# A change to a kernel

A Trainium2 kernel in Tile for eight cores. Each change is traced through the code before it is run; then its result is given, and at the end why.

## The inputs

From the reference program:

~~~python
kernel_name = 'mk_cond_seq_d2_seqx_r4_29cc88'
~~~

The reference program's inputs, by name, type and shape, before any split over the cores:

~~~text
x: bfloat16 [2, 1024, 288]
cond_1152: bfloat16 [2, 288]
L0_cond_P: bfloat16 [288, 64]
L0_cond_W: bfloat16 [2016, 288]
L0_cond_b: bfloat16 [2016]
L1_cond_qkv_w: bfloat16 [288, 864]
L1_cond_qkv_b: bfloat16 [864]
L1_cond_proj_w: bfloat16 [288, 288]
L1_cond_proj_b: bfloat16 [288]
L1_cond_fc1_w: bfloat16 [288, 1152]
L1_cond_fc1_b: bfloat16 [1152]
L1_cond_fc2_w: bfloat16 [1152, 288]
L1_cond_fc2_b: bfloat16 [288]
L1_cond_ada_w: bfloat16 [288, 1728]
L1_cond_ada_b: bfloat16 [1728]
~~~

## The kernel

This version passes the check below. Parts that the changes do not touch are left out, as marked.

~~~python
import numpy as np
from concourse import mybir
import concourse.bass as bass
F32 = mybir.dt.float32
BF = mybir.dt.bfloat16
FH = mybir.dt.float16
FR = mybir.dt.float32r
OP = mybir.AluOpType
AF = mybir.ActivationFunctionType
AX = mybir.AxisListType
NSQ = 3
N_CHOL = 4
N_FAST = 7
N_SWEEP = 10
ADA = (0, 480, 960, 1248)
BIG = 2.0 ** 100
SHIFT = 20.0
SCALE = 18 ** -0.5
LN_SET = "natural_log_exp_and_others"
GELU_SET = "gelu_and_others"
FLIM = 6 * 128 - 0.5
def input_shard_spec():
    return {"x": ("core_a", None, None), "cond_1152": ("core_a", None)}
def _pack(parts, dtype=np.float32):
    off, cols = {}, 0
    for k, v in parts.items():
        off[k] = (cols, v.shape[0], v.shape[1])
        cols += v.shape[1]
    arr = np.zeros((max(v.shape[0] for v in parts.values()), cols), np.float32)
    for k, v in parts.items():
        o, r, w = off[k]
        arr[:r, o:o + w] = v
    return arr, off
def _consts():
    i = np.arange(64)
    eye = np.eye(64)
    up = (i[None, :] > i[:, None]).astype(np.float64)
    a = {"i3": 3.0 * eye, "im3": -3.0 * eye, "ident": eye, "negI": -eye, "mchol": -(up + 0.5 * eye),
         "negM1": -up, "mhI": -0.5 * eye, "i5": 5.0 * eye}
    iu, ju = np.triu_indices(64, 1)
    st = np.concatenate([eye, eye], 0)
    sel = np.zeros((128, 4))
    sel[np.arange(4) * 32, np.arange(4)] = 1.0
    b = {"stk": st, "nstk": -st, "sel": sel}
    p = np.arange(128)
    perm1 = np.zeros((128, 128))
    r8, q, s = p // 16, (p // 4) % 4, p % 4
    perm1[p, q * 32 + s * 8 + r8] = 1.0
    permo = np.zeros((128, 128))
    g, h, t4 = p // 64, (p // 4) % 16, p % 4
    permo[p, h * 8 + g * 4 + t4] = 1.0
    mq = np.zeros((128, 64))
    mk = np.zeros((128, 64))
    tt = np.arange(64) % 4
    for qq in range(4):
# ... lines 56 to 59 left out
        mk[32 * qq + 4] = -BIG
    c = {"identb": np.eye(128), "perm1": perm1,
         "permo": permo, "mq": mq, "mk": mk}
    n = np.arange(64)
    hot = np.stack([iu.reshape(126, 16, 1) == n, ju.reshape(126, 16, 1) == n], 1).astype(np.float16)
    return _pack(a), _pack(b), _pack(c), hot.reshape(126, 2048)
def kernel(tc, ins, outs):
    import ml_dtypes
    nc = tc.nc
    V, S, G, T = nc.vector, nc.scalar, nc.gpsimd, nc.tensor
# ... lines 70 to 76 left out
    with tc.sbuf_pool(name="sb", bufs=1) as sp, tc.sbuf_pool(name="wk", bufs=3) as wk, \
            tc.psum_pool(name="pp", bufs=1) as pp:
        def ps(tag, shape, dt=F32, bufs=1):
            return pp.tile(list(shape), dt, tag=tag, name=tag + "t", bufs=bufs)
        def small(shape, dt=F32):
            return pp.tile(list(shape), dt, tag="s", name="st", bufs=2)
# ... lines 83 to 85 left out
        Pt = sp.tile([96, 3, 64], BF, name="Pt")
        dma(Pt[:], ins["L0_cond_P"][:, :].rearrange("(c p) d -> p c d", p=96))
        ca = sp.tile([64, a_arr.shape[1]], F32, name="ca")
        dma2(ca[:], adram[:, :])
        cc_ = sp.tile([96, 3], BF, name="cc_")
        dma(cc_[:], ins["cond_1152"][0, :].rearrange("(c p) -> p c", p=96))
        cstc = sp.tile([128, c_arr.shape[1]], BF, name="cstc")
        dma2(cstc[:], cdram[:, :])
        cb = sp.tile([128, b_arr.shape[1]], F32, name="cb")
# ... lines 95 to 98 left out
        xA = sp.tile([128, 2, 288], BF, name="xA")
        dma(xA[:], x0.rearrange("(j k p) f -> j p k f", j=4, k=2)[bass.ds(j, 1)].rearrange("o p k f -> (o p) k f"))
        Wt = sp.tile([126, 16, 288], BF, name="Wt")
        wsrc = ins["L0_cond_W"][:, :].rearrange("(p i) f -> p i f", i=16)
        dma(Wt[:, 0:8, :], wsrc[:, 0:8, :])
        aw = sp.tile([96, 3, 1728], BF, name="aw")
# ... lines 105 to 107 left out
        ab = sp.tile([1, 1728], BF, name="ab")
        dma(ab[:], ins["L1_cond_ada_b"][:].unsqueeze(0))
        dma(Wt[:, 8:16, :], wsrc[:, 8:16, :])
        bt = sp.tile([126, 16], BF, name="bt")
        dma(bt[:], ins["L0_cond_b"][:].rearrange("(p i) -> p i", i=16))
        W16 = sp.tile([96, 3, 896], FH, name="W16")
        G.memset(W16[:, :, 864:896], 0.0)
        mIJ = sp.tile([126, 2, 16, 64], FH, name="mIJ")
        dma(mIJ[:].rearrange("p a i n -> p (a i n)"), hdram[:, :])
        qkb = sp.tile([65, 864], BF, name="qkb")
        dma(qkb[64:65, :], ins["L1_cond_qkv_b"][:].unsqueeze(0))
        xB = sp.tile([128, 2, 288], BF, name="xB")
        xbv = x0.rearrange("(h j rh t) f -> j rh h t f", h=16, j=4, rh=2, t=8)
        for rh in range(2):
            dma(xB[:, rh, :], xbv[bass.ds(j, 1), rh].rearrange("o h t f -> (o h) t f"))
        pw = sp.tile([96, 3, 288], BF, name="pw")
        dma(pw[:], ins["L1_cond_proj_w"][:, :].rearrange("(c p) n -> p c n", p=96))
        rows = sp.tile([1, 2, 288], BF, name="rows")
        dma(rows[:, 0, :], ins["L1_cond_proj_b"][:].unsqueeze(0))
        dma(rows[:, 1, :], ins["L1_cond_fc2_b"][:].unsqueeze(0))
        f2 = sp.tile([128, 9, 288], BF, name="f2")
        dma(f2[:], ins["L1_cond_fc2_w"][:, :].rearrange("(m p) n -> p m n", p=128))
        f1 = sp.tile([97, 3, 1152], BF, name="f1")
        dma(f1[0:96], ins["L1_cond_fc1_w"][:, :].rearrange("(c p) n -> p c n", p=96))
        dma(f1[96:97, 2, :], ins["L1_cond_fc1_b"][:].unsqueeze(0))
        def CA(name):
            o, r, w = a_off[name]
            return ca[0:r, o:o + w]
        def CC(name):
            o, r, w = c_off[name]
            return cstc[0:r, o:o + w]
        cbr = sp.tile([128, 132], FR, name="cbr")
        stk, nstk = cbr[:, 0:64], cbr[:, 64:128]
        sel = sp.tile([128, 4], FH, name="sel")
        selb = sp.tile([128, 2, 128], FH, name="selb")
        identb, perm1, permo = CC("identb"), CC("perm1"), CC("permo")
        mq, mk = CC("mq"), CC("mk")
        ident64 = CA("ident")
        def const(val, name, shape=(128, 1), dt=F32, eng=V):
            t_ = sp.tile(list(shape), dt, name=name)
            eng.memset(t_[:], val)
            return t_
        car = sp.tile([64, 4, 64], FR, name="car")
        i3r, im3r, identr, negIr = (car[:, k, :] for k in range(4))
        sil = sp.tile([126, 288], F32, name="sil")
        dg = sp.tile([96, 3, 96], FR, name="dg")
        onesb = const(1.0, "onesb", (128, 128), BF)
        onesr = sp.tile([96, 128], FR, name="onesr")
# ... lines 156 to 163 left out
        def tl(shape, dt, name):
            if name not in cache:
                cache[name] = sp.tile(list(shape), dt, name=name)
            return cache[name]
# ... lines 168 to 172 left out
        Tq = sp.tile([65, 896], FH, name="Tq")
        G.memset(Tq[:, 864:896], 0.0)
        d0 = sp.tile([64, 65], F32, name="d0")
        dn = d0[:, 64:65]
        XT = sp.tile([64, 64], F32, name="XT")
        XTb = sp.tile([64, 64], FH, name="XTb")
        PTf = sp.tile([64, 64], F32, name="PTf")
        dcol = sp.tile([64, 1], F32, name="dcol")
        adT = sp.tile([96, 18], F32, name="adT")
        EXT = sp.tile([64, 1153], FH, name="EXT")
        G0 = sp.tile([64, 1153], FH, name="G0")
        RTI = sp.tile([64, 64], F32, name="RTI")
        xAT = sp.tile([96, 3, 256], BF, name="xAT")
        xBT = sp.tile([96, 3, 256], BF, name="xBT")
        xcT = sp.tile([96, 3, 256], FH, name="xcT")
        sumx = sp.tile([128, 320], F32, name="sumx")
        msq = sp.tile([128, 320], F32, name="msq")
        zt = sp.tile([64, 512], FH, name="zt")
        gate = sp.tile([128, 2, 288], F32, name="gate")
        grow = sp.tile([1, 2, 288], BF, name="grow")
        S.copy(car[:].rearrange("p a b -> p (a b)"), ca[:, 0:256])
        def chain():
            P2 = sp.tile([96, 3, 64], BF, name="P2")
            V.tensor_tensor(P2[:], Pt[:], Pt[:], OP.mult)
            g = small([64, 64])
            for c in range(3):
                T.matmul(g[:], Pt[:, c, :], Pt[:, c, :], start=(c == 0), stop=(c == 2))
            gn = small([64, 65])
            for c in range(3):
# ... lines 202 to 207 left out
            Gn = tl([64, 64], F32, "Gn")
            V.scalar_tensor_tensor(Gn[:], g[:], dn, d0[:, 0:64], OP.mult, OP.mult)
            mch, im3 = CA("mchol"), CA("im3")
            St_ = sp.tile([64, 64], FR, name="St_")
            V.tensor_tensor(St_[:], Gn[:], im3, OP.add)
            TX = wk.tile([64, 128], FR, name="TX")
# ... lines 214 to 216 left out
            for it in range(N_CHOL):
                FT = wk.tile([64, 64], FR, name="FT")
                V.tensor_tensor(FT[:], St, mch, OP.mult)
                if it < N_CHOL - 1:
                    if it > 0:
                        Smt = wk.tile([64, 64], FR, name="Sm")
                        V.tensor_copy(Smt[:], St)
                        Sm = Smt[:]
                        TXn = wk.tile([64, 128], FR, name="TX")
                        V.tensor_copy(TXn[:, 64:128], sp2[:, 64:128])
                        TX = TXn
                    tp = small([64, 64])
                    T.matmul(tp[:], i3r, FT[:], start=True, stop=False)
                    T.matmul(tp[:], Sm, FT[:], start=False, stop=True)
                    sp2 = small([64, 128])
                    T.matmul(sp2[:, 0:64], im3r, identr, start=True, stop=False, skip_group_check=True)
                    yield 0.13, 0.11, 0
                    V.tensor_copy(TX[:, 0:64], tp[:])
                    T.matmul(sp2[:], FT[:], TX[:], start=False, stop=True, skip_group_check=True)
                    St = sp2[:, 0:64]
                    yield (0.4, 0.11, 0.06) if it < N_CHOL - 2 else (0.27, 0.06, 0)
                else:
                    TX = wk.tile([64, 128], FR, name="TX")
# ... lines 240 to 243 left out
            XT0 = sp.tile([64, 64], F32, name="XT0")
# ... lines 245 to 251 left out
            YX = sp.tile([64, 128], F32, name="YX")
# ... lines 253 to 260 left out
            V.tensor_copy(XT[:], xt[:])
            G.tensor_copy(XTb[:], XT[:])
            done.add("xt")
            q1 = small([64, 128])
# ... lines 265 to 268 left out
            QQ = tl([64, 128], F32, "QQ")
            V.scalar_tensor_tensor(QQ[:, 0:64], q1[:, 0:64], 0.5, CA("mhI"), OP.mult, OP.add)
            V.tensor_scalar(QQ[:, 64:128], q1[:, 64:128], 0.5, None, OP.mult)
            QQr = sp.tile([64, 128], FR, name="QQr")
# ... lines 273 to 277 left out
            for it in range(N_SWEEP + 1):
# ... lines 279 to 282 left out
                mp = wk.tile([64, 1], F32, name="mp")
                junk = wk.tile([64, 64], F32, name="junk")
# ... lines 285 to 287 left out
                uh = wk.tile([64, 1], F32, name="uh")
                V.scalar_tensor_tensor(uh[:], mp[:], -0.5, mp[:], OP.is_ge, OP.add)
                Uo = wk.tile([64, 64], dt_, name="Uo" + "er"[fast])
                V.tensor_tensor(Uo[:], rs[:, 0:64], negM1, OP.mult)
                rec = wk.tile([64, 1], F32, name="rec")
                V.reciprocal(rec[:], uh[:])
                LT = wk.tile([64, 64], dt_, name="LT" + "er"[fast])
# ... lines 295 to 298 left out
                if it + 1 < N_SWEEP:
                    rsn = small([64, 128])
                    nf = it + 1 < N_FAST
                    T.matmul(rsn[:], negIr if nf else negI, QQr[:] if nf else QQ[:], start=True, stop=False)
            V.tensor_scalar(dcol[:], mp[:], -0.5, 2.0, OP.is_ge, OP.mult)
            V.tensor_scalar(dcol[:], dcol[:], -1.0, None, OP.add)
            mpe = tl([64, 1], F32, "mpe")
            G.tensor_copy(mpe[:], mp[:])
            rse = tl([64, 128], F32, "rse")
            S.copy(rse[:], rs[:])
        def D(pe=0.0, ops=(), tags="", hold=False, dep=True):
            return pe, [(o[0], float(o[1:])) for o in ops], tags, hold, dep
        zrs, xcfs, done = [], [], set()
        def wait(*names):
            return names
        def th_p():
            yield D(0.3, ["A.2", "A.38"], "M")
            ptp = ps("M", (64, 288), BF)
            for c in range(3):
                T.transpose(ptp[:, 96 * c:96 * c + 96], Pt[:, c, :], identb[0:96, 0:96])
            S.activation(PTf[:], ptp[:, 0:64], AF.Copy, scale=dn)
            S.activation(EXT[:, 864:1152], ptp[:], AF.Copy, scale=dn)
            yield D(0.2, ["A.1", "G.5"], "E")
            pmp = ps("E", (96, 65))
            for c in range(3):
                T.matmul(pmp[:, 0:64], onesb[0:96, 0:96], Pt[:, c, :], start=(c == 0), stop=(c == 2))
            pm = sp.tile([96, 64], F32, name="pm")
            S.activation(pm[:], pmp[:, 0:64], AF.Copy, scale=1.0 / 288)
            G.tensor_tensor(Pc[:], Pt[:], pm[:].unsqueeze(1).broadcast_to([96, 3, 64]), OP.subtract)
            yield D(0.2, ["A.14"], "E")
            cs = ps("E", (64, 1))
            for c in range(3):
                T.matmul(cs[:], Pt[:, c, :], onesb[0:96, 0:1], start=(c == 0), stop=(c == 2))
            S.activation(EXT[:, 1152:1153], cs[:], AF.Copy, scale=dn)
        Pc = sp.tile([96, 3, 64], F32, name="Pc")
        sc = sp.tile([96, 3, 3], F32, name="sc")
        cTb = sp.tile([96, 3], BF, name="cTb")
        cT = sc[:, 2, :]
        vI = sp.tile([126, 16, 64], FH, name="vI")
        vt = sp.tile([126, 16], F32, name="vt")
        VD = (1, 3, 5, 7, 9, 11, 13, 15)
        VP = (0, 2, 4, 6, 8, 10, 12, 14)
        def th_s():
# ... lines 342 to 346 left out
            yield D(0, ["D.37"])
            V.tensor_tensor(dg[:], identb[0:96, 0:96].unsqueeze(1).broadcast_to([96, 3, 96]), cT.unsqueeze(2).broadcast_to([96, 3, 96]), OP.mult)
            yield D(0.26, ["A.3"], "K")
            sib = ps("K", (126, 288))
# ... lines 351 to 353 left out
        def th_dve():
            yield wait("sil")
            for i in VD:
                yield D(0, ["D.37"], dep=False)
                pv = wk.tile([126, 288], BF, name="pv")
                V.scalar_tensor_tensor(pv[:], Wt[:, i, :], 1.0, sil[:], OP.mult, OP.mult, accum_out=vt[:, i:i + 1])
            done.add("vd")
        def th_pool():
            yield wait("sil")
            for i in VP:
                yield D(0, ["G.7", "A.43"], dep=(i == VP[-1]))
                pr = wk.tile([126, 288], F32, name="pr")
                G.tensor_tensor(pr[:], Wt[:, i, :], sil[:], OP.mult)
                pj_ = wk.tile([126, 288], BF, name="pj_")
                S.activation(pj_[:], pr[:], AF.Copy, accum_out=vt[:, i:i + 1])
            done.add("vp")
        def th_e():
            yield wait("vd", "vp")
            yield D(0, ["G.23"])
            G.tensor_copy(cbr[:], cb[:])
# ... lines 374 to 376 left out
            for k in range(2):
                q4 = slice(4 * k, 4 * k + 4)
                yield D(0, ["G.57"], dep=False)
                G.tensor_tensor(vI[:, q4, :], mIJ[:, 0, q4, :], vt[:, q4].unsqueeze(2).broadcast_to([126, 4, 64]), OP.mult)
            yield wait("vi")
            yield D(0.22, [], "E", True, False)
            Aps = ps("E", (128, 64))
# ... lines 384 to 396 left out
            B1 = sp.tile([64, 64], FR, name="B1")
# ... lines 398 to 401 left out
            B2 = sp.tile([64, 64], FR, name="B2")
# ... lines 403 to 407 left out
            B3 = sp.tile([64, 64], FR, name="B3")
            B4 = tl([64, 64], FR, "B4")
            B4s = sp.tile([64, 64], FR, name="B4s")
# ... lines 411 to 413 left out
            pl = sp.tile([64, 4, 64], FR, name="pl")
# ... lines 415 to 425 left out
            eos = sp.tile([64, 128], F32, name="eos")
            S.copy(eos[:], eo[:])
            RR = wk.tile([64, 2, 64], FR, name="RR")
            G.tensor_tensor(RR[:, 0, :], eos[:, 0:64], eos[:, 64:128], OP.add)
            G.tensor_tensor(RR[:, 1, :], eos[:, 0:64], eos[:, 64:128], OP.subtract)
            for k in range(NSQ):
# ... lines 432 to 436 left out
                if k < NSQ - 1:
                    RR = wk.tile([64, 2, 64], FR, name="RR")
# ... lines 439 to 442 left out
        def th_vi():
            yield wait("vt")
            for k in range(4):
                yield D(0, ["A.28"])
                for i in (8 + 2 * k, 9 + 2 * k):
                    S.activation(vI[:, i, :], mIJ[:, 0, i, :], AF.Copy, scale=vt[:, i:i + 1])
            done.add("vi")
        xsq = sp.tile([96, 3, 256], BF, name="xsq")
        def sums(src, dst):
            sm = ps("M", (128, 320))
            for c in range(3):
                if c:
                    yield D(0.27, ["A.32"] if c == 2 else [], "M", c < 2, c == 2)
                for q in range(4):
                    T.matmul(sm[32 * q:32 * q + 32, 0:64], onesb[0:96, 0:32], src[:, c, 64 * q:64 * q + 64],
                             start=(c == 0), stop=False, skip_group_check=True)
                T.matmul(sm[:, 64:320], onesb[0:96, 0:128], src[:, c, :], start=False, stop=(c == 2), skip_group_check=True)
            S.activation(dst[:], sm[:], AF.Copy, scale=1.0 / 288)
        def th_x():
            yield D(0.22, ["A.26"], "Q", True, False)
            tp = ps("Q", (96, 4, 256))
            for c in range(3):
                for k in range(2):
                    T.matmul(tp[:, 2 * c % 3, :].rearrange("p (q k n) -> p k q n", q=4, k=2)[:, k], xA[:, k, 96 * c:96 * c + 96], perm1, start=True, stop=True)
                S.copy(xAT[:, c, :], tp[:, 2 * c % 3, :])
                if c < 2:
                    yield D(0.22, ["A.26"], "Q", c < 1, True)
            done.add("xat")
            yield D(0.27, [], "M", True, False)
            yield from sums(xAT, sumx)
            xcf = sp.tile([96, 3, 256], F32, name="xcf")
            for c in range(3):
                yield D(0, ["D.34"] if c == 1 else ["G.65"], dep=(c == 2))
                (V if c == 1 else G).tensor_tensor(xcf[:, c, :], xAT[:, c, :], sumx[0:96, 64:320], OP.subtract)
            xcfs.append(xcf)
            done.add("xc")
        def th_z():
            yield wait("xat")
            yield D(0.22, [], "Q", True, False)
            zp = ps("Q", (64, 256))
            for c in range(3):
                if c:
                    yield D(0.22, ["A.36"] if c == 2 else [], "Q", c < 2, c == 2)
                T.matmul(zp[:], Pt[:, c, :], xAT[:, c, :], start=(c == 0), stop=(c == 2))
            zr = sp.tile([64, 256], FH, name="zr")
            S.activation(zr[:], zp[:], AF.Copy, scale=dn)
            zrs.append(zr)
            done.add("zr")
        def th_sq():
            yield wait("xct")
            for c in range(3):
                yield D(0, ["A.26"])
                S.activation(xsq[:, c, :], xAT[:, c, :], AF.Square)
            yield D(0.27, [], "M", True, False)
            yield from sums(xsq, msq)
            done.add("sq")
        shc = sp.tile([96, 3], F32, name="shc")
        adr = sp.tile([128, 480], FH, name="adr")
        def th_a():
            yield wait("c")
            yield D(0, ["A.1"])
            S.copy(sel[:], cb[:, 128:132])
            ar = ps("E", (128, 480))
            for c in range(4):
                for hf in range(2):
                    end = c == 3 and hf == 1
                    yield D(0.27, ["A.5"] if end else [], "E", not end, end)
                    for n in range(4):
                        lhs = cTb[:, c:c + 1].broadcast_to([96, 32]) if c < 3 else onesb[0:1, 0:32]
                        c0 = ADA[n] + 240 * hf
                        rhs = aw[:, c, c0:c0 + 240] if c < 3 else ab[:, c0:c0 + 240]
                        T.matmul(ar[32 * n:32 * n + 32, 240 * hf:240 * hf + 240], lhs, rhs, start=(c == 0 and hf == 0), stop=(c == 3),
                                 skip_group_check=True)
            S.copy(adr[:], ar[:])
            done.add("adr")
            yield wait("xc")
            ks = (3, 4, 5, 0, 1, 2, 9, 10, 11, 12, 13, 14)
            yield D(0.6, ["A1.4"], "M")
            ac_ = ps("M", (96, 18, 2))
            for k in ks:
                n = k // 5 if k < 13 else 3
                c0 = 96 * k - ADA[n]
                T.matmul(ac_[:, k, :], adr[:, c0:c0 + 96], sel[:, n:n + 1].broadcast_to([128, 2]),
                         start=True, stop=True, skip_group_check=True)
            one = onesf[0:96]
# ... lines 528 to 532 left out
            S.activation(adT[:, 12:15], ac_[:, 12:15, 0], AF.Identity, bias=one)
            done.add("xct")
            yield D(0, ["G.6"])
            Pcm = sp.tile([96, 3, 65], FH, name="Pcm")
            G.tensor_tensor(Pcm[:, :, 0:64], Pc[:], adT[:, 3:6].unsqueeze(2).broadcast_to([96, 3, 64]), OP.mult)
            G.tensor_copy(Pcm[:, :, 64], adT[:, 0:3])
            for a in range(3):
# ... lines 540 to 545 left out
                yield D(0.25, ["A.68"], "M", False, False)
                T.matmul(pwp[:], identb[64:65, 0:65], qkb[64:65, 288 * a:288 * a + 288], start=False, stop=True)
                S.activation(EXT[:, 288 * a:288 * a + 288], pwp[0:64, :], AF.Copy, scale=dn)
                S.copy(Tq[64:65, 288 * a:288 * a + 288], pwp[64:65, :])
                done.add("ext%d" % a)
            done.add("a")
        def th_g():
            yield wait("xt", "zr")
            yield D(0.21, ["A.26"], "M")
            z2 = ps("M", (64, 256))
            T.matmul(z2[:], XTb[:], zrs[0][:], start=True, stop=True)
            S.copy(zt[:, 0:256], z2[:])
            for o, w in ((1152, 1), (864, 288), (0, 288), (288, 288), (576, 288)):
                if o < 864:
                    yield wait("ext%d" % (o // 288))
                yield D(0.02 + 0.24 * w / 288, ["A.37"], "M")
                xe = ps("M", (64, 288))
                T.matmul(xe[:, 0:w], XTb[:], EXT[:, o:o + w], start=True, stop=True)
                S.copy(G0[:, o:o + w], xe[:, 0:w])
            done.add("g")
        accs = [None] * 3
        def th_acc(a):
            yield wait(*(["xct", "sil", "zr"] + ["e", "a", "g", "gate", "sq"] * (a == 2)))
            for h in range(16):
                yield D(0.08, [], ("Q", "K", "EM")[a], True, False)
                if h == 0:
                    accs[a] = [ps("QK"[a], (128, 1024))[:]] if a < 2 else [ps("E", (128, 512))[:], ps("M", (128, 512))[:]]
                o = 18 * (16 * a + h)
                d = accs[a][0][:, 64 * h:64 * h + 64] if a < 2 else accs[a][h // 8][:, 64 * (h % 8):64 * (h % 8) + 64]
                for c in range(3):
                    if c:
# ... lines 577 to 580 left out
        def th_gate():
            yield wait("adr")
            for k, n, c0 in ((0, 1, 576), (1, 3, 1440)):
                yield D(0, ["G.3"])
                G.tensor_copy(selb[:, k, :], cb[:, 128 + n:129 + n].broadcast_to([128, 128]))
                yield D(0.24, ["A.37"], "E")
                gp = ps("E", (128, 288))
                T.matmul(gp[:], selb[:, k, :], adr[:, c0 - ADA[n]:c0 - ADA[n] + 288], start=True, stop=True)
                S.copy(gate[:, k, :], gp[:])
            done.add("gate")
        def th_fold():
            yield wait("gate", "e")
            yield D(0, ["G1.8"])
            G.tensor_tensor(pw[:], pw[:], gate[0:96, 0:1, :].broadcast_to([96, 3, 288]), OP.mult)
            yield D(0, ["G1.2"])
            G.tensor_tensor(grow[:], rows[:], gate[0:1], OP.mult)
            for m in range(0, 9, 3):
                yield D(0, ["G1.8"])
                G.tensor_tensor(f2[:, m:m + 3], f2[:, m:m + 3], gate[:, 1:2, :].broadcast_to([128, 3, 288]), OP.mult)
        import itertools
        sched = tc.manual_schedule(engines={mybir.EngineType.PE, mybir.EngineType.DVE, mybir.EngineType.Activation, mybir.EngineType.Pool})
        sched.__enter__()
        HOP, SLACK = 0.2, 0.1
# ... lines 604 to 606 left out
        class Th:
            def __init__(self, name, gen, start):
                self.name, self.gen, self.ready, self.names = name, gen, start, ()
                self.step()
            def step(self):
                self.d = next(self.gen, None)
                while self.d is not None and isinstance(self.d[0], str):
                    self.names, self.d = self.d, next(self.gen, None)
                if self.d is None:
                    threads.remove(self) if self in threads else None
# ... lines 617 to 680 left out
        with tc.high_priority():
            cd = next(ch)
        cr = 4.2
        plog = []
        while True:
# ... lines 686 to 691 left out
            with tc.high_priority():
                cd = next(ch, None)
            if cd is None:
                break
# ... lines 696 to 700 left out
        FAR = 1.0e6
        fill(FAR, FAR, FAR, ("e",))
        print("planned", plog, {n: round(t, 1) for n, t in when.items()}, "left", [th.name for th in threads], free)
        def leftover(name):
            th = ([t_ for t_ in threads if t_.name == name] + [None])[0]
            while th is not None and th.d is not None:
                p = th.plan()
                assert p is not None, name
                th.run(p)
                yield
        RTD = sp.tile([64, 64], FH, name="RTD")
        V.tensor_scalar(RTD[:], RTI[:], dcol[:], None, OP.mult)
        zD = tl([65, 512], FH, "zD")
        V.tensor_scalar(zD[0:64, 0:256], zt[:, 0:256], dcol[:], None, OP.mult)
        for _ in range(6):
            fill(FAR, FAR, free["P"] + 0.1, ("k1", "sq", "g"))
        t0 = small([64, 1])
        T.matmul(t0[:], RTD[:], G0[:, 1152:1153], start=True, stop=True)
        Tm = sp.tile([64, 1], FH, name="Tm")
        V.tensor_copy(Tm[:], t0[:])
        for _ in range(6):
            fill(FAR, FAR, free["P"] + 0.1, ("k1", "sq", "g"))
        mps = small([128, 320])
        for q in range(4):
            T.matmul(mps[32 * q:32 * q + 32, 0:64], Tm[:].broadcast_to([64, 32]), zD[0:64, 64 * q:64 * q + 64],
                     start=True, stop=False, skip_group_check=True)
        T.matmul(mps[:, 64:320], Tm[:].broadcast_to([64, 128]), zD[0:64, 0:256], start=False, stop=True, skip_group_check=True)
        mean = sp.tile([128, 320], F32, name="mean")
        V.scalar_tensor_tensor(mean[:], mps[:], 1.0 / 288, sumx[:], OP.mult, OP.add)
        m2 = sp.tile([128, 320], F32, name="m2")
        V.tensor_tensor(m2[:], mean[:], mean[:], OP.mult)
        fill(FAR, FAR, FAR, ("sq", "g", "a", "k0", "k1"))
        sched.__exit__(None, None, None)
        sched = tc.manual_schedule(engines={mybir.EngineType.PE})
        sched.__enter__()
        var = sp.tile([128, 320], F32, name="var")
        V.tensor_tensor(var[:], msq[:], m2[:], OP.subtract)
        V.tensor_scalar(var[:], var[:], 0.0, None, OP.max)
        lnv = sp.tile([128, 320], F32, name="lnv")
        S.activation(lnv[:], var[:], AF.Ln, bias=eps[:])
        S.activation(zD[64:65, 0:256], lnv[64:65, 64:320], AF.Exp, scale=0.5)
        rst2 = sp.tile([128, 2, 64], F32, name="rst2")
        S.activation(rst2[:, 0, :], lnv[:, 0:64], AF.Exp, scale=-1.0, bias=lnsc[:])
        S.activation(rst2[:, 1, :], lnv[:, 0:64], AF.Exp, scale=-0.5)
        for n_ in ("gate", "fold"):
            for _ in leftover(n_):
                pass
        for a in range(2):
            t2 = small([64, 288])
            T.matmul(t2[:], RTD[:], G0[:, 288 * a:288 * a + 288], start=True, stop=True)
            S.copy(Tq[0:64, 288 * a:288 * a + 288], t2[:])
        zrb = tl([64, 256], FH, "zrb")
        for rh in range(2):
            tp = small([96, 3, 128])
            for c in range(3):
                T.matmul(tp[:, c, :], xB[:, rh, 96 * c:96 * c + 96], identb, start=True, stop=True)
            V.tensor_copy(xBT[:, :, 128 * rh:128 * rh + 128], tp[:])
        vacc = leftover("v")
        for _ in itertools.islice(vacc, 24):
            pass
        t2 = small([64, 288])
        T.matmul(t2[:], RTD[:], G0[:, 576:864], start=True, stop=True)
        S.copy(Tq[0:64, 576:864], t2[:])
        zp = small([64, 256])
        for c in range(3):
            T.matmul(zp[:], Pt[:, c, :], xBT[:, c, :], start=(c == 0), stop=(c == 2))
        V.tensor_scalar(zrb[:], zp[:], dn, None, OP.mult)
        Tx = sp.tile([64, 288], FH, name="Tx")
        t2 = small([64, 288])
        T.matmul(t2[:], RTD[:], G0[:, 864:1152], start=True, stop=True)
        S.copy(Tx[:], t2[:])
        z2 = small([64, 256])
        T.matmul(z2[:], XTb[:], zrb[:], start=True, stop=True)
        V.tensor_copy(zt[:, 256:512], z2[:])
        G.tensor_tensor(zD[0:64, 256:512], zt[:, 256:512], dcol[:].broadcast_to([64, 256]), OP.mult)
        def correct(a):
            for h in range(16):
                o = 18 * (16 * a + h)
                d = accs[a][0][:, 64 * h:64 * h + 64] if a < 2 else accs[a][h // 8][:, 64 * (h % 8):64 * (h % 8) + 64]
                for q in range(4):
                    T.matmul(d[32 * q:32 * q + 32, :], Tq[:, o:o + 32], zD[:, 64 * q:64 * q + 64],
                             start=False, stop=True, skip_group_check=True)
        qT = sp.tile([128, 2, 8, 16, 4], FH, name="qT")
        kT = sp.tile([128, 2, 8, 16, 4], FH, name="kT")
        vT = sp.tile([128, 2, 8, 16, 4], BF, name="vT")
        qo, ko, vo = [t_[:].rearrange("p r b h t -> p r h b t") for t_ in (qT, kT, vT)]
        def rb(i, rh, n=16):
            return rst2[:, i, 32 * rh:32 * rh + 32].rearrange("p (b t) -> p b t", b=8).unsqueeze(1).broadcast_to([128, n, 8, 4])
        def av(t_, n):
            return t_.rearrange("p (h r b t) -> p r h b t", h=n, r=2, b=8)
        correct(0)
        correct(1)
        for rh in range(2):
            V.tensor_tensor(qo[:, rh], av(accs[0][0], 16)[:, rh], rb(0, rh), OP.mult)
            S.copy(ko[:, rh], av(accs[1][0], 16)[:, rh])
        for _ in vacc:
            pass
        correct(2)
        for hh in range(2):
            for rh in range(2):
                V.tensor_tensor(vo[:, rh, 8 * hh:8 * hh + 8], av(accs[2][hh], 8)[:, rh], rb(1, rh, 8), OP.mult)
        def blk(t, q, rh, b, n):
            return t[32 * q:32 * q + n, rh, b].rearrange("p h t -> p (h t)")
        sc_ = [ps("Q", (128, 1024)), ps("K", (128, 1024))]
        for q in range(4):
            bank = sc_[q // 2][:, 512 * (q % 2):512 * (q % 2) + 512]
            for g_ in range(2):
                T.matmul(bank[64 * g_:64 * g_ + 64, :], mk[32 * q:32 * q + 5, :], mq[32 * q:32 * q + 5, :].unsqueeze(1).broadcast_to([5, 8, 64]),
                         start=True, stop=False, skip_group_check=True)
        Pe = sp.tile([128, 2, 4, 4, 64], BF, name="Pe")
        for rh in range(2):
            for q in range(4):
                bank = sc_[q // 2][:, 512 * (q % 2):512 * (q % 2) + 512]
                for s in range(4):
                    for g_ in range(2):
                        o = bank[64 * g_:64 * g_ + 64, 256 * rh + 64 * s:256 * rh + 64 * s + 64]
                        T.matmul(o, blk(kT, q, rh, 2 * s + g_, 18), blk(qT, q, rh, 2 * s + g_, 18), start=False, stop=True, skip_group_check=True)
            for k in range(2):
                S.activation(Pe[:, rh, 2 * k:2 * k + 2].rearrange("p q s n -> p q (s n)"),
                             sc_[k][:].rearrange("p (q r n) -> p r q n", q=2, r=2)[:, rh], AF.Exp, bias=shift[:])
        gdm = sp.tile([1, 1], F32, name="gdm")
        S.activation(gdm[:], Pe[0:1, 1, 3, 3, 63:64], AF.Gelu)
        for q in range(4):
            vp = ps("EM"[q % 2], (128, 160), BF)
            for rh in range(2):
                for s in range(4):
                    for g_ in range(2):
                        b = 4 * rh + s
                        T.transpose(vp[64 * g_:64 * g_ + 64, 20 * b:20 * b + 18], blk(vT, q, rh, 2 * s + g_, 18),
                                    identb[32 * q:32 * q + 18, 32 * q:32 * q + 18])
            V.tensor_copy(Vt[:, :, q, :, 0:18], vp[:].rearrange("p (r s d) -> p r s d", r=2, s=4)[:, :, :, 0:18])
        sched.__exit__(None, None, None)
        On = sp.tile([128, 2, 16, 18], BF, name="On")
        mine = sp.tile([128, 2, 288], BF, name="mine")
        x2 = sp.tile([128, 2, 288], F32, name="x2")
        every = sp.tile([128, 2, 8, 288], BF, name="every")
        def half(rh):
            pj = ps("QK"[rh], (128, 288))
            T.matmul(pj[:], zD[0:64, 256 + 128 * rh:256 + 128 * rh + 128], Tx[:], start=True, stop=False)
            T.matmul(pj[:], onesb[0:1, :], grow[:, 0, :], start=False, stop=False)
            rden = tl([128, 2, 16], F32, "rden")[:, rh]
            for g_ in range(2):
                pv_ = ps("EM"[g_], (128, 320))
                for q in range(4):
                    for s in range(4):
                        c0 = 20 * (4 * q + s)
                        T.matmul(pv_[64 * g_:64 * g_ + 64, c0:c0 + 19], Pe[64 * g_:64 * g_ + 64, rh, q, s, :], Vt[64 * g_:64 * g_ + 64, rh, q, s, 0:19],
                                 start=True, stop=True, skip_group_check=True)
                ov_ = pv_[64 * g_:64 * g_ + 64, :].rearrange("p (b d) -> p b d", b=16)
                V.reciprocal(rden[64 * g_:64 * g_ + 64, :], ov_[:, :, 18])
                V.tensor_tensor(On[64 * g_:64 * g_ + 64, rh], ov_[:, :, 0:18],
                                rden[64 * g_:64 * g_ + 64, :].unsqueeze(2).broadcast_to([64, 16, 18]), OP.mult)
            yield
            otp = small([96, 384])
            onr = On[:, rh].rearrange("p b d -> p (b d)")
            for c in range(3):
                T.matmul(otp[:, 128 * c:128 * c + 128], onr[:, 96 * c:96 * c + 96], permo, start=True, stop=True)
            OT = tl([96, 384], BF, "OT%d" % rh)
            S.copy(OT[:], otp[:])
            for c in range(3):
                T.matmul(pj[:], OT[:, 128 * c:128 * c + 128], pw[:, c, :], start=False, stop=(c == 2))
            V.tensor_tensor(x2[:, rh, :], pj[:], xB[:, rh, :], OP.add)
            yield
            st = tl([128, 6], F32, "st%d" % rh)
# ... lines 865 to 873 left out
            for c in range(3):
                T.transpose(htp[:, 128 * c:128 * c + 128], xh[:, 96 * c:96 * c + 96], identb)
            for c in range(3):
                V.tensor_scalar(xhT[0:96, rh, c, :], htp[:, 128 * c:128 * c + 128], adT[:, 12 + c:13 + c], adT[:, 9 + c:10 + c], OP.mult, OP.add)
# ... lines 878 to 894 left out
        def checks():
            negI, negM1 = CA("negI"), CA("negM1")
            rs = rse
            for it in range(3):
                mp = wk.tile([64, 1], F32, name="mp")
                junk = wk.tile([64, 64], F32, name="junk")
# ... lines 901 to 903 left out
                uh = wk.tile([64, 1], F32, name="uh")
                V.scalar_tensor_tensor(uh[:], mp[:], -0.5, mp[:], OP.is_ge, OP.add)
                Uo = wk.tile([64, 64], F32, name="Uoe")
                V.tensor_tensor(Uo[:], rs[:, 0:64], negM1, OP.mult)
                rec = wk.tile([64, 1], F32, name="rec")
                V.reciprocal(rec[:], uh[:])
                LT = wk.tile([64, 64], F32, name="LTe")
# ... lines 911 to 920 left out
            G.tensor_scalar(ck[:, 2:3], ck[:, 2:3], 0.5, None, OP.subtract)
            G.tensor_tensor(ck[:, 2:3], ck[:, 2:3], dcol[:], OP.mult)
            G.tensor_scalar(good[0:64, 2:3], ck[:, 2:3], 0.0, None, OP.is_ge)
            fe = tl([64, 64], F32, "fe")
            G.tensor_tensor(fe[:], FTe_[:], ident64, OP.subtract)
            junk = wk.tile([64, 64], F32, name="junk")
            V.scalar_tensor_tensor(junk[:], fe[:], 1.0, fe[:], OP.mult, OP.mult, accum_out=ck[:, 0:1])
            G.tensor_scalar(good[0:64, 0:1], ck[:, 0:1], 1e-3, None, OP.is_le)
            junk = wk.tile([64, 64], F32, name="junk")
# ... lines 930 to 933 left out
        def exact_path():
# ... lines 935 to 939 left out
            M = tl([64, 128], F32, "Mel")
            co = tl([64, 4], F32, "coel")
            jk = tl([64, 64], F32, "jkel")
            def eliminate(w, signs):
                with tc.For_i(0, 64, 1) as k:
                    k1 = bass.ds(k, 1)
                    rb_ = small([64, 128])
                    ek = tl([64, 64], F32, "ekel")
                    G.tensor_copy(ek[:], ident64[:, k1].broadcast_to([64, 64]))
                    T.matmul(rb_[:, 0:w], ek[:], M[:, 0:w], start=True, stop=True)
                    rw = tl([64, 128], F32, "rwel")
# ... lines 951 to 959 left out
            def pivots():
                V.scalar_tensor_tensor(jk[:], M[:, 0:64], 1.0, ident64, OP.mult, OP.mult, accum_out=co[:, 0:1])
            X1, X2, X2T, Yx = (tl([64, 64], F32, n_) for n_ in ("X1el", "X2el", "X2T", "Yel"))
            def mm(dst, lhsT, rhs):
                o = small([64, 128])
                T.matmul(o[:, 0:64], lhsT, rhs, start=True, stop=True)
                S.copy(dst, o[:, 0:64])
# ... lines 967 to 979 left out
            mm(XT[:], X1[:], X2T[:])
            G.tensor_copy(XTb[:], XT[:])
            mm(M[:, 0:64], PTf[:], XT[:])
            eliminate(64, True)
            pivots()
            V.tensor_scalar(dcol[:], co[:, 0:1], 0.0, 2.0, OP.is_ge, OP.mult)
            V.tensor_scalar(dcol[:], dcol[:], -1.0, None, OP.add)
            nsq = 12
            Uf = tl([128, 64], F32, "Uf")
# ... lines 989 to 1009 left out
            RF = tl([64, 2, 64], F32, "RF")
# ... lines 1011 to 1017 left out
            V.tensor_tensor(RTI[:], RF[:, 1, :], ident64, OP.subtract)
            for zr_, o in ((zrs[0], 0), (cache["zrb"], 256)):
                z2 = small([64, 256])
                T.matmul(z2[:], XTb[:], zr_[:], start=True, stop=True)
                S.copy(zt[:, o:o + 256], z2[:])
            for o, w in ((0, 288), (288, 288), (576, 288), (864, 288), (1152, 1)):
                xe = small([64, 288])
                T.matmul(xe[:, 0:w], XTb[:], EXT[:, o:o + w], start=True, stop=True)
                S.copy(G0[:, o:o + w], xe[:, 0:w])
            V.tensor_scalar(RTD[:], RTI[:], dcol[:], None, OP.mult)
            G.tensor_tensor(zD[0:64, :], zt[:], dcol[:].broadcast_to([64, 512]), OP.mult)
            t0 = small([64, 1])
            T.matmul(t0[:], RTD[:], G0[:, 1152:1153], start=True, stop=True)
            V.tensor_copy(Tm[:], t0[:])
            for a in range(4):
                t2 = small([64, 288])
                T.matmul(t2[:], RTD[:], G0[:, 288 * a:288 * a + 288], start=True, stop=True)
                S.copy(Tq[0:64, 288 * a:288 * a + 288] if a < 3 else Tx[:], t2[:])
            mps = small([128, 320])
            for q in range(4):
                T.matmul(mps[32 * q:32 * q + 32, 0:64], Tm[:].broadcast_to([64, 32]), zD[0:64, 64 * q:64 * q + 64],
                         start=True, stop=False, skip_group_check=True)
            T.matmul(mps[:, 64:320], Tm[:].broadcast_to([64, 128]), zD[0:64, 0:256], start=False, stop=True, skip_group_check=True)
            V.scalar_tensor_tensor(mean[:], mps[:], 1.0 / 288, sumx[:], OP.mult, OP.add)
            G.tensor_tensor(m2[:], mean[:], mean[:], OP.mult)
            G.tensor_tensor(var[:], msq[:], m2[:], OP.subtract)
            V.tensor_scalar(var[:], var[:], 0.0, None, OP.max)
            S.activation(lnv[:], var[:], AF.Ln, bias=eps[:])
            S.activation(zD[64:65, 0:256], lnv[64:65, 64:320], AF.Exp, scale=0.5)
            S.activation(rst2[:, 0, :], lnv[:, 0:64], AF.Exp, scale=-1.0, bias=lnsc[:])
            S.activation(rst2[:, 1, :], lnv[:, 0:64], AF.Exp, scale=-0.5)
            for a in range(3):
                dst, sc1 = (qT, kT, vT)[a], (0, None, 1)[a]
                qf = tl([128, 16, 64], F32, "qf")
                with tc.For_i(0, 16, 1) as h:
                    d = small([128, 64])
                    o = bass.ds(h * 18 + 288 * a, 32)
                    wh, th_ = tl([96, 3, 32], FH, "whx"), tl([65, 32], FH, "thx")
                    G.tensor_copy(wh[:], W16[:, :, o])
                    G.tensor_copy(th_[:], Tq[:, o])
                    for q in range(4):
                        for c in range(3):
                            T.matmul(d[32 * q:32 * q + 32, :], wh[:, c, :], xcT[:, c, 64 * q:64 * q + 64],
                                     start=(c == 0), stop=False, skip_group_check=True)
                        T.matmul(d[32 * q:32 * q + 32, :], th_[:], zD[:, 64 * q:64 * q + 64],
                                 start=False, stop=True, skip_group_check=True)
                    S.copy(qf[:, bass.ds(h, 1), :].rearrange("p o n -> p (o n)"), d[:])
                for rh in range(2):
                    src = qf[:].rearrange("p h (r b t) -> p r h b t", r=2, b=8)[:, rh]
                    to = (qo, ko, vo)[a][:, rh]
                    if sc1 is None:
                        S.copy(to, src)
                    else:
                        V.tensor_tensor(to, src, rb(sc1, rh), OP.mult)
            Sf = tl([128, 4, 512], F32, "Sf")
            mx = tl([128, 4, 8], F32, "mxs")
            for q in range(4):
                bank = small([128, 512])
                for g_ in range(2):
                    T.matmul(bank[64 * g_:64 * g_ + 64, :], mq[32 * q:32 * q + 5, :], mk[32 * q:32 * q + 5, :].unsqueeze(1).broadcast_to([5, 8, 64]),
                             start=True, stop=False, skip_group_check=True)
                for rh in range(2):
# ... lines 1080 to 1084 left out
                V.tensor_tensor(Sf[:, q, :].rearrange("p (b n) -> p b n", b=8), bank[:].rearrange("p (b n) -> p b n", b=8),
                                mx[:, q, :].unsqueeze(2).broadcast_to([128, 8, 64]), OP.subtract)
            Pn = tl([128, 4, 512], BF, "Pn")
            S.activation(Pn[:].rearrange("p q n -> p (q n)"), Sf[:].rearrange("p q n -> p (q n)"), AF.Exp)
            S.activation(gdm[:], Pn[0:1, 0, 0:1], AF.Gelu)
            for q in range(4):
                for rh in range(2):
                    pt_ = small([128, 256])
                    for s in range(4):
                        for g_ in range(2):
                            p0 = 64 * g_
                            T.matmul(pt_[p0:p0 + 64, 64 * s:64 * s + 64], Pn[p0:p0 + 64, q, 256 * rh + 64 * s:256 * rh + 64 * s + 64],
                                     identb[p0:p0 + 64, p0:p0 + 64], start=True, stop=True, skip_group_check=True)
                    S.copy(Pe[:, rh, q].rearrange("p s n -> p (s n)"), pt_[:])
                vp = ps("EM"[q % 2], (128, 160), BF)
                for rh in range(2):
                    for s in range(4):
                        for g_ in range(2):
                            b = 4 * rh + s
                            T.transpose(vp[64 * g_:64 * g_ + 64, 20 * b:20 * b + 18], blk(vT, q, rh, 2 * s + g_, 18),
                                        identb[32 * q:32 * q + 18, 32 * q:32 * q + 18])
                S.copy(Vt[:, :, q, :, 0:18], vp[:].rearrange("p (r s d) -> p r s d", r=2, s=4)[:, :, :, 0:18])
            for h_ in (half(0), half(1)):
# ... lines 1108 to 1123 left out
        flag = sp.tile([1, 1], mybir.dt.int32, name="flag")
# ... lines 1125 to 1140 left out
        for rh in range(2):
# ... lines 1142 to 1144 left out
~~~

## The check

Each version is built for the chip and then run in the instruction-level simulator with its race detector on. The run must end, and the outputs must be finite and agree with the reference within bounds. A version can fail by a data race, a semaphore race, a deadlock, NaN or inf, wrong values, a read of memory that it has not written, or a refusal by the build. The simulator fills memory that was never written with NaN and refuses most reads of bytes that still belong to an earlier tile. Tile gives a tile its slot at its first write; tiles of one tag take their slots in the order in which the code first writes them, while other ready work may be reordered; a deadlock over slots is found when the kernel is built.

## Change 1, to the kernel above

~~~diff
--- before.py
+++ after.py
@@ -19,6 +19,7 @@
 LN_SET = "natural_log_exp_and_others"
 GELU_SET = "gelu_and_others"
 FLIM = 6 * 128 - 0.5
+V_EARLY, V_MID = 24, 16
 def input_shard_spec():
     return {"x": ("core_a", None, None), "cond_1152": ("core_a", None)}
 def _pack(parts, dtype=np.float32):
@@ -489,7 +490,7 @@
             zrs.append(zr)
             done.add("zr")
         def th_sq():
-            yield wait("xct")
+            yield wait("xc")
             for c in range(3):
                 yield D(0, ["A.26"])
                 S.activation(xsq[:, c, :], xAT[:, c, :], AF.Square)
@@ -749,30 +750,31 @@
             t2 = small([64, 288])
             T.matmul(t2[:], RTD[:], G0[:, 288 * a:288 * a + 288], start=True, stop=True)
             S.copy(Tq[0:64, 288 * a:288 * a + 288], t2[:])
-        zrb = tl([64, 256], FH, "zrb")
-        for rh in range(2):
-            tp = small([96, 3, 128])
-            for c in range(3):
-                T.matmul(tp[:, c, :], xB[:, rh, 96 * c:96 * c + 96], identb, start=True, stop=True)
-            V.tensor_copy(xBT[:, :, 128 * rh:128 * rh + 128], tp[:])
         vacc = leftover("v")
-        for _ in itertools.islice(vacc, 24):
+        for _ in itertools.islice(vacc, V_EARLY):
             pass
-        t2 = small([64, 288])
-        T.matmul(t2[:], RTD[:], G0[:, 576:864], start=True, stop=True)
-        S.copy(Tq[0:64, 576:864], t2[:])
-        zp = small([64, 256])
-        for c in range(3):
-            T.matmul(zp[:], Pt[:, c, :], xBT[:, c, :], start=(c == 0), stop=(c == 2))
-        V.tensor_scalar(zrb[:], zp[:], dn, None, OP.mult)
+        def side():
+            for rh in range(2):
+                tp = small([96, 3, 128])
+                for c in range(3):
+                    T.matmul(tp[:, c, :], xB[:, rh, 96 * c:96 * c + 96], identb, start=True, stop=True)
+                V.tensor_copy(xBT[:, :, 128 * rh:128 * rh + 128], tp[:])
+            t2 = small([64, 288])
+            T.matmul(t2[:], RTD[:], G0[:, 864:1152], start=True, stop=True)
+            V.tensor_copy(Tx[:], t2[:])
+            yield
+            zp = small([64, 256])
+            for c in range(3):
+                T.matmul(zp[:], Pt[:, c, :], xBT[:, c, :], start=(c == 0), stop=(c == 2))
+            zrb = tl([64, 256], FH, "zrb")
+            V.tensor_scalar(zrb[:], zp[:], dn, None, OP.mult)
+            yield
+            z2 = small([64, 256])
+            T.matmul(z2[:], XTb[:], zrb[:], start=True, stop=True)
+            V.tensor_tensor(zD[0:64, 256:512], z2[:], dcol[:].broadcast_to([64, 256]), OP.mult)
+            yield
         Tx = sp.tile([64, 288], FH, name="Tx")
-        t2 = small([64, 288])
-        T.matmul(t2[:], RTD[:], G0[:, 864:1152], start=True, stop=True)
-        S.copy(Tx[:], t2[:])
-        z2 = small([64, 256])
-        T.matmul(z2[:], XTb[:], zrb[:], start=True, stop=True)
-        V.tensor_copy(zt[:, 256:512], z2[:])
-        G.tensor_tensor(zD[0:64, 256:512], zt[:, 256:512], dcol[:].broadcast_to([64, 256]), OP.mult)
+        sd = side()
         def correct(a):
             for h in range(16):
                 o = 18 * (16 * a + h)
@@ -793,12 +795,8 @@
         for rh in range(2):
             V.tensor_tensor(qo[:, rh], av(accs[0][0], 16)[:, rh], rb(0, rh), OP.mult)
             S.copy(ko[:, rh], av(accs[1][0], 16)[:, rh])
-        for _ in vacc:
+        for _ in itertools.islice(vacc, V_MID):
             pass
-        correct(2)
-        for hh in range(2):
-            for rh in range(2):
-                V.tensor_tensor(vo[:, rh, 8 * hh:8 * hh + 8], av(accs[2][hh], 8)[:, rh], rb(1, rh, 8), OP.mult)
         def blk(t, q, rh, b, n):
             return t[32 * q:32 * q + n, rh, b].rearrange("p h t -> p (h t)")
         sc_ = [ps("Q", (128, 1024)), ps("K", (128, 1024))]
@@ -818,6 +816,16 @@
             for k in range(2):
                 S.activation(Pe[:, rh, 2 * k:2 * k + 2].rearrange("p q s n -> p q (s n)"),
                              sc_[k][:].rearrange("p (q r n) -> p r q n", q=2, r=2)[:, rh], AF.Exp, bias=shift[:])
+        t2 = small([64, 288])
+        T.matmul(t2[:], RTD[:], G0[:, 576:864], start=True, stop=True)
+        V.tensor_copy(Tq[0:64, 576:864], t2[:])
+        for _ in vacc:
+            pass
+        correct(2)
+        for hh in range(2):
+            for rh in range(2):
+                V.tensor_tensor(vo[:, rh, 8 * hh:8 * hh + 8], av(accs[2][hh], 8)[:, rh], rb(1, rh, 8), OP.mult)
+        next(sd)
         gdm = sp.tile([1, 1], F32, name="gdm")
         S.activation(gdm[:], Pe[0:1, 1, 3, 3, 63:64], AF.Gelu)
         for q in range(4):
@@ -828,6 +836,8 @@
                         b = 4 * rh + s
                         T.transpose(vp[64 * g_:64 * g_ + 64, 20 * b:20 * b + 18], blk(vT, q, rh, 2 * s + g_, 18),
                                     identb[32 * q:32 * q + 18, 32 * q:32 * q + 18])
+            if q < 2:
+                next(sd)
             V.tensor_copy(Vt[:, :, q, :, 0:18], vp[:].rearrange("p (r s d) -> p r s d", r=2, s=4)[:, :, :, 0:18])
         sched.__exit__(None, None, None)
         On = sp.tile([128, 2, 16, 18], BF, name="On")
~~~

### Trace

1. The hunks, in order.
 (a) A module constant `V_EARLY, V_MID = 24, 16`.
 (b) `th_sq` waits on `"xc"` instead of `"xct"`. It touches `xsq`, `xAT` and PSUM tag "M".
 (c) The inline block for `xBT`, `Tq[0:64, 576:864]`, `zrb`, `Tx` and `zD[0:64, 256:512]` is removed. A generator `side()` holds most of it, on tag "s". Two evacuations move to `V`, and `zt[:, 256:512]` is bypassed.
 (d) After the q/k evacuation only `V_MID` steps of `vacc` run. The rest of `vacc` and `correct(2)`, with the `vo` writes, leave that place.
 (e) After the scores come the `t2` for `Tq[0:64, 576:864]`, the rest of `vacc`, `correct(2)`, the `vo` writes and `next(sd)`.
 (f) `next(sd)` is called inside the transpose loop for q = 0 and q = 1.

2. Hunk (b): can `th_sq` read `xAT` early? `xAT` is complete at `done.add("xat")`, which `th_x` reaches before `done.add("xc")`. `xc` therefore implies that `xAT` is written, and Tile orders the data. The thread also takes tag "M" in `sums`, with `hold` set true on its first steps, as in `th_x`. How `plan` and `run` honour the hold is left out, so no claim rests on that. `th_acc(2)` still waits for `sq`.

3. Hunk (c): does the generator run fully? It has three yields. The first `next(sd)` does `xBT` and `Tx`. The call at q = 0 does `zp` and `zrb`, and the call at q = 1 does `z2` and `zD[0:64, 256:512]`. All three precede `half(rh)`, which reads `zD[0:64, 256 + 128 * rh:...]` and `Tx`. `exact_path` uses `cache["zrb"]`, and `tl` has put the name there by q = 0. `Tx` is a closure name bound before the first `next`. The exact path writes `zt[:, 256:512]` itself through `S.copy(zt[:, o:o + 256], z2[:])` before reading `zt`. The order inside the generator is sound.

4. Operand rules: `V.tensor_tensor(zD[0:64, 256:512], z2[:], dcol...)` has one PSUM input and one SBUF input and writes SBUF. The Trainium skill's PSUM page forbids a second PSUM tensor input to a VectorE instruction, and this one has only one. The other moved evacuations are VectorE copies out of PSUM, which are legal too.

5. Slots of tag "s" (2 buffers): the first `next(sd)` takes tp(0), tp(1) and then `t2`. `t2` reuses tp(0)'s slot after `V.tensor_copy(xBT...)`. That copy depends only on earlier PE work, so PE in its fixed order does not block itself. The next tiles, `zp` and `z2`, are each evacuated by one `V` instruction with no dependence on later PE work. VectorE is not in the second `manual_schedule`, whose set is `{PE}`. No cycle shows.

6. Banks E and M: `accs[2]` sits in E and M until the `vo` products read it. The scores between use tags Q and K, in `sc_`, which wait for the q and k evacuations of `accs[0]` and `accs[1]`. `vp = ps("EM"[q % 2], ...)` is first written after `correct(2)` and the `vo` products in PE order. No conflict appears, and the closing line is the `vo` loop placed before the transposes.

7. The moved write of `Tq[0:64, 576:864]`: who reads those columns, and when? The obvious reader is `correct(2)`, with o from 576 upward. It follows the new `V.tensor_copy(Tq[0:64, 576:864], t2[:])`, so that reader is served. But `correct` reads `Tq[:, o:o + 32]`, 32 columns at a stride of 18, so each read overhangs its head by 14 columns. The trips must be run for a = 0 and a = 1.

8. a = 0: h = 0 gives o = 0, columns 0 to 31. h = 8 gives o = 144, columns 144 to 175. h = 15 gives o = 270, columns 270 to 301. The loop `for a in range(2)` before it writes rows 0:64 of columns 0 to 575, so all of these are written.

9. a = 1: h = 0 gives o = 288, columns 288 to 319. h = 14 gives o = 18 * 30 = 540, columns 540 to 571, still written. h = 15 gives o = 18 * 31 = 558, columns 558 to 589. Columns 576 to 589 of rows 0:64 lie beyond what that loop wrote.

10. Can another line have written `Tq[0:64, 576:590]`? After the tile's creation, `G.memset(Tq[:, 864:896], 0.0)` covers only the last 32 columns. In `th_a`, `S.copy(Tq[64:65, 288 * a:288 * a + 288], ...)` writes row 64 alone. The earlier kernel wrote them by `S.copy(Tq[0:64, 576:864], t2[:])` ahead of `correct(0)`. The change places that write after the scores, hence after `correct(1)`. The remaining `S.copy(Tq[0:64, ...])` is in `exact_path`, later still. `Tq` is a one-off tile of pool `sp`, so no earlier tenant under that name fills it.

11. Could scheduling lift the write ahead of the read? PE is in manual order, so the `t2` matmul that feeds the write comes after `correct(1)`'s matmuls. The write is also a later access to bytes already read, so Tile makes it wait. The read of unwritten bytes happens on every schedule.

12. Where does it lead? For h = 15 the stationary operand has 32 columns, of which 18 to 31 hold unwritten values in rows 0:64. Outputs at partitions 32q+18 to 32q+31 become NaN, columns 960 to 1023 of `accs[1]`. `S.copy(ko[:, rh], ...)` reads them for `kT`. The scores use `blk(kT, q, rh, ..., 18)`, only the first 18 partitions of each quadrant, so they do not read those rows. The damage is confined to discarded rows, but the matmul itself reads memory never written.

13. The remaining places: `correct(2)` at h = 15 reads o = 846, columns 846 to 877, covered by the write to 863 and the memset from 864. `half` reads `Vt`, still filled after each q's transposes. `V_EARLY` + `V_MID` = 40 steps, and the later `for _ in vacc` takes whatever is left.

14. Weighing: the only certain fault is the overhang of `correct(1)` at h = 15 into `Tq[0:64, 576:590]`, whose write now comes later. It is met at the matmul, before NaN could reach any output, and the NaN rows are not consumed by the scores. The forecast is a read of memory never written. NaN on the way is the alternative naming of the same event.

Verdict before the run: it reads memory that it has not written, or goes out of bounds (chance of passing: 4 in 100).

### Result

The version read memory that it had not written, or went out of bounds.

~~~text
concourse.bass_interp.WorkerFailure: Worker process crashed during simulation: 1 (exit code 1), 2 (exit code 1), 3 (exit code 1), 4 (exit code 1), 5 (exit code 1), 6 (exit code 1), 7 (exit code 1), 8 (exit code 1)
Worker 1 raised RuntimeError: Attempt to read data for sbuf tensor Tq_177 (id: 40) accessed memory that's partially uninitialized
(The other workers' errors are in this exception's `raised`, and on stderr.)
~~~

## Trying a fix

Steps 9 and 10 found it: `Tq_177` is the tile `Tq`, partially uninitialized at columns 576 to 589 of rows 0:64. A repair must fill these before `correct(1)`. A zero fill beside the existing `G.memset` keeps the late `V.tensor_copy` where the change put it.

~~~diff
--- before.py
+++ after.py
@@ -174,4 +174,5 @@
         Tq = sp.tile([65, 896], FH, name="Tq")
         G.memset(Tq[:, 864:896], 0.0)
+        G.memset(Tq[0:64, 576:590], 0.0)
         d0 = sp.tile([64, 65], F32, name="d0")
         dn = d0[:, 64:65]
~~~

The last head of `correct(1)` now reads zeros in its 14 overhanging columns, which reach only the discarded partitions 18 to 31 of each quadrant. The real values still overwrite them before `correct(2)`, and Tile orders that write after the earlier reads. No tile or slot is added. The remaining risk is a fault hidden behind the stop, in the moved `side()` steps or the late `vacc` steps, whose planner is left out; steps 3, 5 and 6 hold. Chance of passing: 90 in 100.

The patched version passed the check.

The run confirms that zeros in `Tq[0:64, 576:590]` clear the stop and that the check finds no fault behind it; the patched version was not run on a chip. It is a cure and gives up no part of the change, at the price of one more Pool memset. The zeros change only values that the printed path throws away, so the patch removes the read of unwritten memory and no wrong result. The try's "must fill these" is too strict: a read of only 18 columns for that head would also avoid the unwritten bytes. The forecast's "reads zeros in its 14 overhanging columns" holds for rows 0:64 only: row 64 has the values from `th_a`. No other printed place needs mending.

## Why change 1 failed

By the check's rule, a matmul may not read unwritten memory, even for outputs that are thrown away. Before the change, `S.copy(Tq[0:64, 576:864], t2[:])` stood ahead of `correct(0)`.

On a chip the stray columns feed output rows 32q+18 to 32q+31. The score matmuls take 18 rows per quadrant, so by the printed code those values are discarded on this path.

The trace in hindsight. The forecast of the trace was right. Steps 7 to 11 decided it and hold. Step 14 is false in "NaN on the way is the alternative naming of the same event": the simulator refused the read itself, so no matmul result came of it. For the same reason "become NaN" in step 12 did not happen in the run. Step 6 is wrong if its "in PE order" is taken to cover the `vo` products: they run on `V`, and `vp` comes after them because it waits for the slots of tags E and M. Steps 2 and 13 touch left-out lines (`plan`, `run`, the body of `th_acc`); the verdict did not rest on them. No second fault was named, none showed, and the patched version keeps the side generator and the late write.

To carry over. When a write to part of a tile is moved later, compute the full column span of every read that now precedes it, including reads wider than their stride that overhang into the moved part.
